# A change to a kernel

A Trainium2 kernel in Tile for eight cores. Each change is traced through the code before it is run; then its result is given, and at the end why.

## The reference

~~~python
import numpy as np
import jax
import jax.numpy as jnp
def _softmax(x, axis=-1):
    return jax.nn.softmax(x, axis=axis)
def _gelu(x):
    return jax.nn.gelu(x, approximate=True)
def _silu(x):
    return jax.nn.silu(x)
def _sigmoid(x):
    return jax.nn.sigmoid(x)
def _layernorm(x, axis=-1, eps=1e-05):
    m = jnp.mean(x, axis=axis, keepdims=True)
    v = jnp.var(x, axis=axis, keepdims=True)
    return (x - m) / jnp.sqrt(v + eps)
def _scatter_add(tgt, idx, src, axis=0):
    return tgt.at[idx].add(src)
def _segment_sum(src, seg, n):
    return jax.ops.segment_sum(src, seg, n)
kernel_name = 'mk_xattn_ffn_d1_seqx_r2_265ded'
def setup_float32(seed: int=0):
    np.random.seed(seed)
    _w = jnp.asarray
    def _rec_inputs():
        import jax
        import jax.numpy as jnp
        _rk = jax.random.key(0)
        x = -0.0003929 + 0.9999 * jax.random.normal(jax.random.fold_in(_rk, 1), (2, 2048, 512), jnp.float32)
        _lenS = 2048 - jax.random.randint(jax.random.fold_in(_rk, 7), (2,), 0, max(1, 2048 // 4) + 1, jnp.int32)
        _lenS2 = 77 - jax.random.randint(jax.random.fold_in(_rk, 8), (2,), 0, max(1, 77 // 4) + 1, jnp.int32)
        _ctx_768P = jax.random.normal(jax.random.fold_in(_rk, 11), (2, 16, 384), jnp.float32)
        _ctx_768c = jax.random.dirichlet(jax.random.fold_in(_rk, 511), 0.3 * jnp.ones((16,), jnp.float32), (2, 77))
        _ctx_768t = jnp.einsum('bsk,bkd->bsd', _ctx_768c, _ctx_768P)
        _ctx_768t = _ctx_768t * jax.lax.rsqrt(jnp.mean(jnp.square(_ctx_768t)) + 1e-12) * 0.953939
        ctx_768 = -0.00055796 + 0.999787 * (_ctx_768t + 0.3 * jax.random.normal(jax.random.fold_in(_rk, 611), (2, 77, 384), jnp.float32))
        return (x, ctx_768)
    x, ctx_768 = _rec_inputs()
    def _L0_xattn_setup():
        import jax, jax.numpy as jnp
        import numpy as np
        D = 512
        L = 384
        H = 16
        EPS = 1e-05
        def layer_norm(x, g, b):
            mu = jnp.mean(x, axis=-1, keepdims=True)
            var = jnp.var(x, axis=-1, keepdims=True)
            return (x - mu) * jax.lax.rsqrt(var + EPS) * g + b
        key = jax.random.key(0)
        ks = jax.random.split(key, 8)
        B, T, N = (4, 2048, 256)
        sq = lambda d: 1.0 / np.sqrt(d)
        return {'x': jax.random.normal(ks[0], (B, T, D), jnp.float32), 'xf': jax.random.normal(ks[1], (B, N, L), jnp.float32), 'norm_g': jnp.ones((D,), jnp.float32), 'norm_b': jnp.zeros((D,), jnp.float32), 'tnorm_g': jnp.ones((L,), jnp.float32), 'tnorm_b': jnp.zeros((L,), jnp.float32), 'Wq': jax.random.normal(ks[2], (D, D), jnp.float32) * sq(D), 'bq': jnp.zeros((D,), jnp.float32), 'Wk': jax.random.normal(ks[3], (L, D), jnp.float32) * sq(L), 'bk': jnp.zeros((D,), jnp.float32), 'Wv': jax.random.normal(ks[4], (L, D), jnp.float32) * sq(L), 'bv': jnp.zeros((D,), jnp.float32)}
    _L0_xattn_all = _L0_xattn_setup()
    _L0_xattn_in = {k: v for k, v in _L0_xattn_all.items() if k in ('norm_g', 'norm_b', 'tnorm_g', 'tnorm_b', 'Wq', 'bq', 'Wk', 'bk', 'Wv', 'bv')}
    del _L0_xattn_all
    def _L0_ffn_setup():
        import jax, jax.numpy as jnp
        import numpy as np
        D_MODEL, D_FF, RANK = (512, 2048, 128)
        B, S = (4, 2048)
        key = jax.random.key(0)
        ks = jax.random.split(key, 7)
        return {'x': jax.random.normal(ks[0], (B, S, D_MODEL), dtype=jnp.float32), 'U1': jax.random.normal(ks[1], (D_MODEL, RANK), dtype=jnp.float32) * 0.02, 'V1': jax.random.normal(ks[2], (RANK, D_FF), dtype=jnp.float32) * 0.02, 'b1': jnp.zeros((D_FF,), dtype=jnp.float32), 'U2': jax.random.normal(ks[3], (D_FF, RANK), dtype=jnp.float32) * 0.02, 'V2': jax.random.normal(ks[4], (RANK, D_MODEL), dtype=jnp.float32) * 0.02, 'b2': jnp.zeros((D_MODEL,), dtype=jnp.float32)}
    _L0_ffn_all = _L0_ffn_setup()
    _L0_ffn_in = {k: v for k, v in _L0_ffn_all.items() if k in ('U1', 'V1', 'b1', 'U2', 'V2', 'b2')}
    del _L0_ffn_all
    return {'x': x, 'ctx_768': ctx_768, 'L0_xattn_norm_g': _L0_xattn_in['norm_g'], 'L0_xattn_norm_b': _L0_xattn_in['norm_b'], 'L0_xattn_tnorm_g': _L0_xattn_in['tnorm_g'], 'L0_xattn_tnorm_b': _L0_xattn_in['tnorm_b'], 'L0_xattn_Wq': _L0_xattn_in['Wq'], 'L0_xattn_bq': _L0_xattn_in['bq'], 'L0_xattn_Wk': _L0_xattn_in['Wk'], 'L0_xattn_bk': _L0_xattn_in['bk'], 'L0_xattn_Wv': _L0_xattn_in['Wv'], 'L0_xattn_bv': _L0_xattn_in['bv'], 'L0_ffn_U1': _L0_ffn_in['U1'], 'L0_ffn_V1': _L0_ffn_in['V1'], 'L0_ffn_b1': _L0_ffn_in['b1'], 'L0_ffn_U2': _L0_ffn_in['U2'], 'L0_ffn_V2': _L0_ffn_in['V2'], 'L0_ffn_b2': _L0_ffn_in['b2']}
def reference_float32(x, ctx_768, L0_xattn_norm_g, L0_xattn_norm_b, L0_xattn_tnorm_g, L0_xattn_tnorm_b, L0_xattn_Wq, L0_xattn_bq, L0_xattn_Wk, L0_xattn_bk, L0_xattn_Wv, L0_xattn_bv, L0_ffn_U1, L0_ffn_V1, L0_ffn_b1, L0_ffn_U2, L0_ffn_V2, L0_ffn_b2):
    import jax
    import jax.numpy as jnp
    def _L0_xattn_ref(x, xf, norm_g, norm_b, tnorm_g, tnorm_b, Wq, bq, Wk, bk, Wv, bv):
        import jax, jax.numpy as jnp
        import numpy as np
        D = 512
        L = 384
        H = 16
        EPS = 1e-05
        def layer_norm(x, g, b):
            mu = jnp.mean(x, axis=-1, keepdims=True)
            var = jnp.var(x, axis=-1, keepdims=True)
            return (x - mu) * jax.lax.rsqrt(var + EPS) * g + b
        B, T, _ = x.shape
        N = xf.shape[1]
        hd = D // H
        xn = layer_norm(x, norm_g, norm_b)
        xfn = layer_norm(xf, tnorm_g, tnorm_b)
        q = (xn @ Wq + bq).reshape(B, T, H, hd)
        k = (xfn @ Wk + bk).reshape(B, N, H, hd)
        v = (xfn @ Wv + bv).reshape(B, N, H, hd)
        scores = jnp.einsum('bthd,bnhd->bhtn', q, k) / jnp.sqrt(jnp.float32(hd))
        w = jax.nn.softmax(scores, axis=-1)
        y = jnp.einsum('bhtn,bnhd->bthd', w, v).reshape(B, T, D)
        return y
    def _L0_ffn_ref(x, U1, V1, b1, U2, V2, b2):
        import jax, jax.numpy as jnp
        import numpy as np
        D_MODEL, D_FF, RANK = (512, 2048, 128)
        B, S = (4, 2048)
        P = jnp.einsum('bsd,dr->bsr', x, U1)
        H = jax.nn.gelu(jnp.einsum('bsr,rf->bsf', P, V1) + b1)
        Q = jnp.einsum('bsf,fr->bsr', H, U2)
        return jnp.einsum('bsr,rd->bsd', Q, V2) + b2
    x = x + _L0_xattn_ref(_layernorm(x, axis=-1), ctx_768, L0_xattn_norm_g, L0_xattn_norm_b, L0_xattn_tnorm_g, L0_xattn_tnorm_b, L0_xattn_Wq, L0_xattn_bq, L0_xattn_Wk, L0_xattn_bk, L0_xattn_Wv, L0_xattn_bv)
    x = x + _L0_ffn_ref(_layernorm(x, axis=-1), L0_ffn_U1, L0_ffn_V1, L0_ffn_b1, L0_ffn_U2, L0_ffn_V2, L0_ffn_b2)
    return x
_drawn_inputs = setup_float32
def setup_float32(seed=0):
    import zlib
    import numpy as np
    out = dict(_drawn_inputs(seed))
    spreads = {'L0_xattn_norm_g': (1.0, 0.2),
     'L0_xattn_norm_b': (0.0, 0.476),
     'L0_xattn_tnorm_g': (1.0, 0.2),
     'L0_xattn_tnorm_b': (0.0, 0.1),
     'L0_xattn_bq': (0.0, 0.476),
     'L0_xattn_bk': (0.0, 2.0),
     'L0_xattn_bv': (0.0, 0.1),
     'L0_ffn_b1': (0.0, 0.8),
     'L0_ffn_b2': (0.0, 0.8)}
    factors = {'L0_ffn_U1': 6.289, 'L0_ffn_V1': 6.251, 'L0_ffn_U2': 4.494, 'L0_ffn_V2': 4.735}
    for name, (base, spread) in spreads.items():
        noise = np.random.default_rng([zlib.crc32(name.encode()), seed]).standard_normal(out[name].shape)
        drawn = base * np.exp(spread * noise) if base else spread * noise
        out[name] = jnp.asarray(drawn.astype(out[name].dtype))
    for name, factor in factors.items():
        out[name] = (out[name] * factor).astype(out[name].dtype)
    return out
def setup_inputs():
    return {k: jnp.asarray(v).astype(jnp.bfloat16) for k, v in setup_float32(0).items()}
def reference(**inputs):
    out = reference_float32(**{k: v.astype(jnp.float32) for k, v in inputs.items()})
    return jax.tree.map(lambda v: v.astype(jnp.bfloat16), out)
~~~

## The kernel

This version passes the check below.

~~~python
import ml_dtypes
import numpy as np
import concourse.bass as bass
from concourse import mybir
from concourse.libnrt import PhysicalAddress, get_dma_mask_from_physical, logical_to_physical_core_id
BF = mybir.dt.bfloat16
F32 = mybir.dt.float32
AX = mybir.AxisListType
ALU = mybir.AluOpType
AF = mybir.ActivationFunctionType
ENG = mybir.EngineType
H, HD, N, D, L = 16, 32, 77, 512, 384
HN = H * N
NCH = 10
EPS = 1e-5
PAIRS = 2
TOK = 256
def input_shard_spec():
    return {"x": ("core_a", ("core_b", "hbm"), None), "ctx_768": ("core_a", None, None)}
def _route(arm):
    rank = arm.logical % 8
    root = logical_to_physical_core_id((arm.logical - rank) % 128, arm.node_id_4 & 1, trn_type="TRN2")
    return rank, PhysicalAddress.from_phys(root), get_dma_mask_from_physical(arm.pa.phys % 128, root)
def _arrivals(arm):
    me = arm.pa.phys % 128
    n = 0
    for r in range(1, 8):
        src = logical_to_physical_core_id((arm.logical + r) % 128, arm.node_id_4 & 1, trn_type="TRN2")
        n += bin(get_dma_mask_from_physical(src, me)).count("1")
    return n
def _chunk_heads(c):
    h0 = (128 * c) // N
    h1 = min((128 * c + 127) // N, H - 1)
    return h0, h1 - h0 + 1
def _consts():
    ident = np.eye(128, dtype=np.float32)
    vmask = np.zeros((128, 30), np.float32)
    sel = np.zeros((128, NCH * 128), np.float32)
    for c in range(NCH):
        h0, nh = _chunk_heads(c)
        for p in range(128):
            col = 128 * c + p
            if col < HN:
                vmask[p, 3 * c + col // N - h0] = 1.0
                sel[col // N, col] = -1.0
    rep = np.zeros((128, 3 * N), np.float32)
    for n in range(3 * N):
        rep[n % N, n] = 1.0
    early = np.concatenate([ident, vmask], axis=1)
    late = np.concatenate([sel, rep, np.ones((128, 1), np.float32)], axis=1)[0:N]
    return early.astype(ml_dtypes.bfloat16), late.astype(ml_dtypes.bfloat16)
GSPAN = [(0, 3), (2, 5), (4, 8), (7, 10)]
KW = 564
SEG = [(0, 6), (6, 12), (12, 16)]
def kernel(tc, ins, outs):
    nc = tc.nc
    out = outs[0]
    x = ins["x"]
    ctx = ins["ctx_768"]
    w = {k.replace("L0_xattn_", "").replace("L0_ffn_", "f_"): v for k, v in ins.items()}
    of = out.rearrange("b (c i p) d -> p (b c) i d", p=128, i=4)
    early, late = _consts()
    cst_d = nc.inline_tensor(early, name="kconsts")
    lat_d = nc.inline_tensor(late, name="kconsts2")
    with (
        tc.sbuf_pool(name="const", bufs=1) as cp,
        tc.sbuf_pool(name="work", bufs=2) as wp,
        tc.sbuf_pool(name="small", bufs=6) as sp,
        tc.psum_pool(name="pa", bufs=2) as pa_,
        tc.psum_pool(name="pd", bufs=2) as pd_,
        tc.psum_pool(name="py", bufs=4) as py,
    ):
        class Alternate:
            n = 0
            both = True
            def tile(self, shape, dt, tag, name="pt"):
                p = (pa_, pd_)[self.n % 2] if self.both else pa_
                self.n += 1
                return p.tile(shape, dt, tag=tag, name=name)
        pp = Alternate()
        x_sb = [cp.tile([128, D], BF, name=f"x{i}") for i in range(4)]
        vec1 = cp.tile([18, 128], BF, name="vec1")
        vec2 = cp.tile([16, 128], BF, name="vec2")
        where = {"norm_g": (vec1, 0), "norm_b": (vec1, 4), "tnorm_g": (vec1, 8), "tnorm_b": (vec1, 11), "bq": (vec1, 14), "f_b1": (vec2, 0)}
        def load_vec(eng, nm):
            v, r = where[nm]
            n = w[nm].shape[0] // 128
            eng.dma_start(out=v[r:r + n, :], in_=w[nm].rearrange("(a b) -> a b", b=128))
        ctx_sb = cp.tile([N, L], BF, name="ctx")
        cst = cp.tile([128, 158], BF, name="cst")
        ident = cst[:, 0:128]
        vmask = cst[:, 128:158]
        wk = cp.tile([128, 3, D], BF, name="wk")
        wq = cp.tile([128, 4, D], BF, name="wq")
        wv = cp.tile([128, 3, D], BF, name="wv")
        sel = cp.tile([128, NCH * 128], BF, name="sel")
        rep = cp.tile([N, 3 * N + 1], BF, name="rep")
        bk = cp.tile([1, D], BF, name="bk")
        bv = cp.tile([1, D], BF, name="bv")
        u1 = cp.tile([128, 4, 128], BF, name="u1")
        v1 = cp.tile([128, 2048], BF, name="v1")
        u2 = cp.tile([128, 16, 128], BF, name="u2")
        v2 = cp.tile([128, D], BF, name="v2")
        b2 = cp.tile([128, D], BF, name="b2")
        zero = cp.tile([128, D], BF, name="zero")
        mhalf = cp.tile([128, 3], F32, name="mhalf")
        ones = cp.tile([1, 128], BF, name="ones")
        kz = cp.tile([128, 4 * KW], BF, name="kz")
        xnT = [cp.tile([128, 4, TOK], BF, name=f"xnT{j}") for j in range(PAIRS)]
        xh = [cp.tile([128, D], BF, name=f"xh{i}") for i in range(4)]
        qTs = [cp.tile([128, 4, TOK], BF, name=f"qT{j}") for j in range(PAIRS)]
        ch = cp.tile([N, L], BF, name="ch")
        vblk = cp.tile([128, 30, HD + 1], BF, name="vblk")
        cT = cp.tile([128, 3, N], BF, name="cT")
        vs = cp.tile([N, D], BF, name="vs")
        vcol1 = cp.tile([128, 18], F32, name="vcol1")
        vcol2 = cp.tile([128, 16], F32, name="vcol2")
        x1 = [cp.tile([128, D], BF, name=f"x1_{i}") for i in range(4)]
        xb = [cp.tile([128, D], F32, name=f"xb{i}") for i in range(4)]
        mT = [cp.tile([128, TOK], BF, name=f"mT{j}") for j in range(PAIRS)]
        eT = [cp.tile([128, NCH, TOK], BF, name=f"eT{j}") for j in range(PAIRS)]
        b1z = cp.tile([128, 2048], BF, name="b1z")
        onesq = cp.tile([128, 128], BF, name="onesq")
        u1c = cp.tile([128, 4, 128], BF, name="u1c")
        mean = cp.tile([128, 128], BF, name="mean")
        x1T = [cp.tile([128, 4, 128], BF, name=f"x1T{i}") for i in range(4)]
        pr = [cp.tile([128, 128], BF, name=f"pr{i}") for i in range(4)]
        pT = [cp.tile([128, 128], BF, name=f"pT{i}") for i in range(4)]
        gT = [cp.tile([128, 16, 128], BF, name=f"g{i}") for i in range(4)]
        qF = [cp.tile([128, 128], BF, name=f"qF{i}") for i in range(4)]
        obuf = [cp.tile([128, D], BF, name=f"o{i}") for i in range(4)]
        recv = [cp.tile([128, 8, D], BF, name=f"recv{i}") for i in range(4)]
        def col(nm, k):
            v, r = where[nm]
            return (vcol1 if v is vec1 else vcol2)[:, r + k:r + k + 1]
        def loads():
            sy, ac, po = nc.sync, nc.scalar, nc.gpsimd
            def xl(eng, i):
                eng.dma_start(out=x_sb[i][:], in_=x[0, i * 128:(i + 1) * 128, :])
            xl(sy, 0)
            ac.dma_start(out=ctx_sb[:], in_=ctx[0])
            xl(sy, 1)
            ac.dma_start(out=cst[:], in_=cst_d[:, :])
            load_vec(sy, "norm_g")
            load_vec(sy, "norm_b")
            load_vec(ac, "tnorm_g")
            load_vec(ac, "tnorm_b")
            load_vec(po, "bq")
            po.dma_start(out=bk[:], in_=w["bk"].rearrange("(o d) -> o d", o=1))
            po.dma_start(out=wk[:], in_=w["Wk"].rearrange("(k p) d -> p k d", p=128))
            sy.dma_start(out=wq[:], in_=w["Wq"].rearrange("(k p) d -> p k d", p=128))
            xl(sy, 2)
            xl(sy, 3)
            load_vec(sy, "f_b1")
            sy.dma_start(out=wv[:], in_=w["Wv"].rearrange("(k p) d -> p k d", p=128))
            sy.dma_start(out=bv[:], in_=w["bv"].rearrange("(o d) -> o d", o=1))
            sy.dma_start(out=sel[0:H, :], in_=lat_d[0:H, 0:NCH * 128])
            sy.dma_start(out=rep[:], in_=lat_d[:, NCH * 128:NCH * 128 + 3 * N + 1])
            sy.dma_start(out=u1[:], in_=w["f_U1"].rearrange("(k p) r -> p k r", p=128))
            sy.dma_start(out=v1[:], in_=w["f_V1"][:, :])
            sy.dma_start(out=b2[:], in_=w["f_b2"][:].partition_broadcast(128))
            sy.dma_start(out=u2[:], in_=w["f_U2"].rearrange("(k p) r -> p k r", p=128))
            sy.dma_start(out=v2[:], in_=w["f_V2"][:, :])
        def setup():
            nc.vector.memset(zero[:], 0.0)
            nc.vector.memset(mhalf[:], -0.5)
            nc.vector.memset(ones[:], 1.0)
            nc.vector.memset(mean[:], -1.0 / D)
            nc.vector.memset(sel[:], 0.0)
            nc.vector.memset(kz[:], 0.0)
        def gelu_table():
            nc.scalar.activation(dummy[:], mhalf[:, 0:1], AF.Gelu_apprx_tanh)
        dummy = cp.tile([128, 1], F32, name="dummy")
        def setup2():
            nc.scalar.activation(dummy[:], mhalf[:, 0:1], AF.Exp)
            busy(10)
        def busy(n):
            wu = pp.tile([128, D], F32, tag="a", name="wu")
            for r in range(n):
                nc.tensor.matmul(wu[:], lhsT=zero[:, 0:128], rhs=zero[:], start=True, stop=True)
        def ln_stats(srcs, p, ab):
            n = len(srcs)
            st = sp.tile([128, 3, 6], F32, tag="st", name="st")
            mv = sp.tile([128, 3, 2], F32, tag="mv", name="mv")
            ve = sp.tile([128, 3], F32, tag="ve", name="ve")
            rs = sp.tile([128, 3], F32, tag="rs", name="rs")
            for i, src in enumerate(srcs):
                nc.vector.bn_stats(out=st[:p[i], i, :], in_=src)
            for i in range(n):
                nc.vector.bn_aggr(out=mv[:p[i], i, :], in_=st[:p[i], i, :])
            nc.vector.tensor_scalar(ve[:p[0], 0:n], mv[:p[0], 0:n, 1], ab[0], ab[1], op0=ALU.mult, op1=ALU.add)
            nc.gpsimd.tensor_tensor(rs[:p[0], 0:n], ve[:p[0], 0:n], mhalf[:p[0], 0:n], op=ALU.pow)
            return [(mv[:p[i], i, 0:1], rs[:p[i], i:i + 1]) for i in range(n)]
        def ln_apply(dst, src, mr, eng=None):
            mu, rs = mr
            (eng or nc.vector).tensor_scalar(dst, src, mu, rs, op0=ALU.subtract, op1=ALU.mult)
        XAB = (1.0 + EPS, EPS * EPS)
        def vectors1():
            vps = pp.tile([128, 1024], BF, tag="a")
            nc.tensor.transpose(vps[:, 0:18], vec1[:], ident[0:18, 0:18])
            nc.vector.tensor_copy(vcol1[:], vps[:, 0:18])
        def vectors2():
            vps = pp.tile([128, 1024], BF, tag="a")
            nc.tensor.transpose(vps[:, 0:16], vec2[:], ident[0:16, 0:16])
            nc.vector.tensor_copy(vcol2[:], vps[:, 0:16])
        def xT(j, act):
            for kk in range(2):
                ps = py.tile([128, 4, TOK], BF, tag="y", name="xps")
                for t in range(2):
                    for k in range(2):
                        nc.tensor.transpose(ps[:, k, t * 128:(t + 1) * 128], xh[2 * j + t][:, (2 * kk + k) * 128:(2 * kk + k + 1) * 128], ident)
                for k in range(2 * kk, 2 * kk + 2):
                    if kk in act:
                        nc.scalar.activation(xnT[j][:, k, :], ps[:, k % 2, :], AF.Identity, bias=col("norm_b", k), scale=col("norm_g", k))
                    else:
                        nc.vector.tensor_scalar(xnT[j][:, k, :], ps[:, k % 2, :], col("norm_g", k), col("norm_b", k), op0=ALU.mult, op1=ALU.add)
        def q_proj(j, g):
            ps = py.tile([128, TOK], F32, tag="y", name="qps")
            for k in range(4):
                nc.tensor.matmul(ps[:], lhsT=wq[:, k, g * 128:(g + 1) * 128], rhs=xnT[j][:, k, :], start=(k == 0), stop=(k == 3))
            nc.scalar.activation(qTs[j][:, g, :], ps[:], AF.Identity, bias=col("bq", g), scale=1.0)
        def ctx_T():
            cps = pp.tile([128, 8, 128], BF, tag="a")
            for k in range(3):
                nc.tensor.transpose(cps[:, k, 0:N], ch[:, k * 128:(k + 1) * 128], ident[0:N, 0:N])
            for k in range(3):
                nc.vector.tensor_scalar(cT[:, k, :], cps[:, k, 0:N], col("tnorm_g", k), col("tnorm_b", k), op0=ALU.mult, op1=ALU.add)
        def k_proj():
            kv = kz[:].rearrange("p (g c) -> p g c", c=KW)
            for gg in range(2):
                kps = py.tile([128, 4, 128], F32, tag="y", name="kps")
                for g in range(2):
                    nc.tensor.matmul(kps[:, g, 0:N], lhsT=bk[:, (2 * gg + g) * 128:(2 * gg + g + 1) * 128], rhs=ones[:, 0:N], start=(g == 0), stop=False, skip_group_check=True)
                for g in range(2):
                    for k in range(3):
                        nc.tensor.matmul(kps[:, g, 0:N], lhsT=wk[:, k, (2 * gg + g) * 128:(2 * gg + g + 1) * 128], rhs=cT[:, k, :], start=False, stop=(k == 2), skip_group_check=True)
                for h in range(4):
                    dst = kv[HD * h:HD * h + HD, 2 * gg:2 * gg + 2, N * h:N * h + N]
                    nc.scalar.copy(dst, kps[HD * h:HD * h + HD, 0:2, 0:N])
        def v_proj():
            vp = py.tile([128, D], F32, tag="y", name="vp")
            for k in range(3):
                nc.tensor.matmul(vp[0:N], lhsT=cT[:, k, :], rhs=wv[:, k, :], start=(k == 0), stop=False)
            nc.tensor.matmul(vp[0:N], lhsT=ones[:, 0:N], rhs=bv[:], start=False, stop=True)
            nc.scalar.copy(vs[:], vp[0:N])
        def v_blocks(half):
            ns = 15 - half
            rp = py.tile([128, D], F32, tag="y", name="rp")
            for q in range(5):
                c = 5 * half + q
                h0, _ = _chunk_heads(c)
                nh = min(3, H - h0)
                s = (128 * c) % N
                nc.tensor.matmul(rp[:, 96 * q:96 * q + 32 * nh], lhsT=rep[:, s:s + 128], rhs=vs[:, 32 * h0:32 * (h0 + nh)], start=True, stop=True)
            nc.vector.tensor_tensor(
                vblk[:, 15 * half:15 * half + ns, 0:HD], rp[:, 0:32 * ns].rearrange("p (h d) -> p h d", d=HD),
                vmask[:, 15 * half:15 * half + ns].unsqueeze(2).broadcast_to([128, ns, HD]), op=ALU.mult)
        last_exp = [None]
        mxs = {}
        def s_seg(j, t, q):
            a, b = SEG[q]
            if q == 0:
                mxs[j, t] = sp.tile([128, H], BF, tag="mx", name="mx")
            ps = pp.tile([128, 512], F32, tag="a")
            h = a
            while h < b:
                e = min(b, (h // 4 + 1) * 4)
                g = h // 4
                o = KW * g - 4 * N * g
                nc.tensor.matmul(ps[:, (h - a) * N:(e - a) * N], lhsT=qTs[j][:, g, t * 128:(t + 1) * 128], rhs=kz[:, o + h * N:o + e * N], start=True, stop=True)
                h = e
            nc.vector.reduce_max(out=mxs[j, t][:, a:b], in_=ps[:, 0:(b - a) * N].rearrange("p (h n) -> p h n", n=N), axis=AX.X)
        def max_T(j):
            mp = pp.tile([H, 1024], BF, tag="a")
            for t in range(2):
                nc.tensor.transpose(mp[:, t * 128:(t + 1) * 128], mxs[j, t][:], ident)
            nc.vector.tensor_copy(mT[j][0:H, :], mp[:, 0:TOK])
        def scores_exp(j, c0):
            ps = pp.tile([128, 2, TOK], F32, tag="a")
            for c in (c0, c0 + 1):
                o = ps[:, c - c0]
                first = True
                for g in range(4):
                    a, b = GSPAN[g]
                    if a <= c < b:
                        s = 512 * g + (c - 2 * g) * 128
                        nc.tensor.matmul(o, lhsT=kz[:, s:s + 128], rhs=qTs[j][:, g, :], start=first, stop=False)
                        first = False
                nc.tensor.matmul(o, lhsT=sel[:, c * 128:(c + 1) * 128], rhs=mT[j][:], start=False, stop=True)
            last_exp[0] = nc.scalar.activation(eT[j][:, c0:c0 + 2, :], ps[:], AF.Exp, scale=float(1.0 / np.sqrt(HD)))
        yps = {}
        def pv(i):
            j, t = i // 2, i % 2
            yp = yps[i] = [py.tile([128, 8, HD + 1], F32, tag="y", name=f"yp{hf}") for hf in range(2)]
            started = [False, False]
            for c in range(NCH):
                h0, nh = _chunk_heads(c)
                for hf in range(2):
                    a, b = max(h0, 8 * hf), min(h0 + nh, 8 * hf + 8)
                    if a >= b:
                        continue
                    last = (c == NCH - 1) if hf else (b == 8 and (128 * (c + 1) >= 8 * N))
                    nc.tensor.matmul(
                        yp[hf][:, a - 8 * hf:b - 8 * hf, :].rearrange("p h d -> p (h d)"),
                        lhsT=eT[j][:, c, t * 128:(t + 1) * 128],
                        rhs=vblk[:, 3 * c + a - h0:3 * c + b - h0, :].rearrange("p h d -> p (h d)"),
                        start=not started[hf], stop=last, skip_group_check=True)
                    started[hf] = True
        def recip(i):
            ri = sp.tile([128, H], F32, tag="ri", name="ri")
            for hf in range(2):
                nc.vector.reciprocal(out=ri[:, 8 * hf:8 * hf + 8].unsqueeze(2), in_=yps[i][hf][:, :, HD:HD + 1])
            return ri, wp.tile([128, H, HD], BF, tag="ys", name="ys")
        def scale(i, hf, ry):
            ri, ys = ry
            nc.vector.tensor_tensor(ys[:, 8 * hf:8 * hf + 8, :], yps[i][hf][:, :, 0:HD], ri[:, 8 * hf:8 * hf + 8].unsqueeze(2).broadcast_to([128, 8, HD]), op=ALU.mult)
        def resid(i, ry):
            (nc.gpsimd if i == 3 else nc.vector).tensor_tensor(x1[i][:], ry[1][:].rearrange("p h d -> p (h d)"), x_sb[i][:], op=ALU.add)
        def residual_bias(i):
            nc.gpsimd.tensor_tensor(xb[i][:], x1[i][:], b2[:], op=ALU.add)
        class Stats:
            def __init__(self, src):
                self.src = src
                self.st = sp.tile([128, 6], F32, tag="st1", name="st1")
                self.mv = sp.tile([128, 2], F32, tag="mv1", name="mv1")
                self.ve = sp.tile([128, 1], F32, tag="ve1", name="ve1")
                self.rs = sp.tile([128, 1], F32, tag="rs1", name="rs1")
            def bn(self):
                nc.vector.bn_stats(out=self.st[:], in_=self.src)
            def aggr(self):
                nc.vector.bn_aggr(out=self.mv[:], in_=self.st[:])
            def rstd(self):
                nc.vector.tensor_scalar(self.ve[:], self.mv[:, 1:2], 1.0, EPS, op0=ALU.mult, op1=ALU.add)
                nc.gpsimd.tensor_tensor(self.rs[:], self.ve[:], mhalf[:, 0:1], op=ALU.pow)
        hps = {}
        def center_u1():
            ps = pp.tile([128, 128], F32, tag="a", name="cps1")
            for k in range(4):
                nc.tensor.matmul(ps[:], lhsT=mean[:], rhs=u1[:, k, :], start=(k == 0), stop=(k == 3))
            nc.vector.tensor_tensor(u1c[:], u1[:], ps[:].unsqueeze(1).broadcast_to([128, 4, 128]), op=ALU.add)
        def x1_T(i, eng):
            ps = py.tile([128, 8, 128], BF, tag="y", name="hps")
            for k in range(4):
                nc.tensor.transpose(ps[:, k, :], x1[i][:, k * 128:(k + 1) * 128], ident)
            if eng is nc.scalar:
                nc.scalar.copy(x1T[i][:], ps[:, 0:4, :])
            else:
                nc.vector.tensor_copy(x1T[i][:], ps[:, 0:4, :])
        def p_mm(i, st):
            ps = py.tile([128, 128], F32, tag="y", name="pps")
            for k in range(4):
                nc.tensor.matmul(ps[:], lhsT=x1T[i][:, k, :], rhs=u1c[:, k, :], start=(k == 0), stop=(k == 3))
            nc.vector.tensor_scalar(pr[i][:], ps[:], st.rs[:], None, op0=ALU.mult)
        qps = {}
        def p_T(i):
            ps = py.tile([128, 1024], BF, tag="y", name="pTp")
            nc.tensor.transpose(ps[:, 0:128], pr[i][:], ident)
            nc.vector.tensor_copy(pT[i][:], ps[:, 0:128])
        hd = []
        def hidden_banks():
            pp.both = False
            for d in range(2):
                hd.append(pd_.tile([128, 4, 128], F32, tag="a", name=f"hd{d}"))
                nc.tensor.matmul(hd[d][:].rearrange("p a b -> p (a b)"), lhsT=zero[:, 0:128], rhs=zero[:], start=True, stop=True)
        def seed(q):
            nc.vector.tensor_copy(hd[q // 2][:], vcol2[:, 4 * q:4 * q + 4].unsqueeze(2).broadcast_to([128, 4, 128]))
        def v1_gelu(i, q, mode):
            hp = hd[q // 2] if mode == "D" else pp.tile([128, 4, 128], F32, tag="a", name="hp")
            for f in range(4 * q, 4 * q + 4):
                nc.tensor.matmul(hp[:, f % 4, :], lhsT=v1[:, f * 128:(f + 1) * 128], rhs=pT[i][:], start=(mode != "D"), stop=(mode != "T"), skip_group_check=(mode == "D"))
                if mode == "T":
                    nc.tensor.matmul(hp[:, f % 4, :], lhsT=b1z[:, f * 128:(f + 1) * 128], rhs=onesq[:], start=False, stop=True)
            if mode != "A":
                nc.scalar.activation(gT[i][:, 4 * q:4 * q + 4, :], hp[:], AF.Gelu_apprx_tanh)
            else:
                for f in range(4 * q, 4 * q + 4):
                    nc.scalar.activation(gT[i][:, f, :], hp[:, f % 4, :], AF.Gelu_apprx_tanh, bias=col("f_b1", f), scale=1.0)
        def u2_mm(i, q):
            if q == 0:
                qps[i] = py.tile([128, 128], F32, tag="y", name="qp")
            for f in range(4 * q, 4 * q + 4):
                nc.tensor.matmul(qps[i][:], lhsT=u2[:, f, :], rhs=gT[i][:, f, :], start=(f == 0), stop=(f == 15))
        def q_copy(i):
            nc.vector.tensor_copy(qF[i][:], qps[i][:])
        def v2_out(i):
            op = py.tile([128, D], F32, tag="y", name="op")
            nc.tensor.matmul(op[:], lhsT=qF[i][:], rhs=v2[:], start=True, stop=True)
            nc.vector.tensor_tensor(obuf[i][:], op[:], xb[i][:], op=ALU.add)
        with tc.collective(replica_groups=[list(range(8))], shared_outs=[r[:] for r in recv], sems=4) as cc:
            def send(i):
                for arm in tc.SwitchCoreId([ENG.Pool, ENG.SP], n=256):
                    rank, pa, mask = _route(arm)
                    if rank != 0:
                        cc.remote_dma(recv[i][:, rank, :], obuf[i][:], remote_sem=cc.sems[i], pid=pa.pnc, routing_id=pa.rid, dma_engine_mask=mask)
                    else:
                        if i == 0:
                            cc.wait_entry_barrier(synchronizes=[r[:] for r in recv])
                        cc.wait_inc(cc.sems[i], _arrivals(arm), acquire=[recv[i][:]])
                        nc.sync.dma_start(out=of[:, 0, i], in_=obuf[i][:])
                        nc.sync.dma_start(out=of[:, 1:8, i], in_=recv[i][:, 1:8])
            with tc.manual_schedule(engines={ENG.PE, ENG.Activation, ENG.DVE, ENG.Pool, ENG.SP}):
                setup()
                loads()
                setup2()
                n = ln_stats([x_sb[0][:], x_sb[1][:]], (128, 128), XAB)
                nk = ln_stats([ctx_sb[:]], (N,), (1.0, EPS))
                ln_apply(xh[0][:], x_sb[0][:], n[0])
                ln_apply(xh[1][:], x_sb[1][:], n[1])
                vectors1()
                ln_apply(ch[:], ctx_sb[:], nk[0])
                busy(2)
                xT(0, (0,))
                ctx_T()
                busy(3)
                q_proj(0, 0)
                q_proj(0, 1)
                n = ln_stats([x_sb[2][:], x_sb[3][:]], (128, 128), XAB)
                nc.gpsimd.tensor_copy(vblk[:, :, HD:HD + 1], vmask.unsqueeze(2))
                nc.gpsimd.memset(onesq[:], 1.0)
                nc.gpsimd.memset(b1z[:], 0.0)
                nc.gpsimd.dma_start(out=b1z[0:1, :], in_=w["f_b1"].rearrange("(o d) -> o d", o=1))
                for j in range(PAIRS):
                    nc.gpsimd.memset(mT[j][:], 0.0)
                k_proj()
                q_proj(0, 2)
                ln_apply(xh[2][:], x_sb[2][:], n[0])
                ln_apply(xh[3][:], x_sb[3][:], n[1])
                s_seg(0, 0, 0)
                q_proj(0, 3)
                xT(1, (0, 1))
                s_seg(0, 0, 1)
                s_seg(0, 0, 2)
                s_seg(0, 1, 0)
                s_seg(0, 1, 1)
                v_proj()
                s_seg(0, 1, 2)
                q_proj(1, 0)
                max_T(0)
                q_proj(1, 1)
                scores_exp(0, 0)
                q_proj(1, 2)
                v_blocks(0)
                v_blocks(1)
                q_proj(1, 3)
                center_u1()
                scores_exp(0, 2)
                s_seg(1, 0, 0)
                scores_exp(0, 4)
                s_seg(1, 0, 1)
                s_seg(1, 0, 2)
                scores_exp(0, 6)
                s_seg(1, 1, 0)
                s_seg(1, 1, 1)
                scores_exp(0, 8)
                s_seg(1, 1, 2)
                pv(0)
                pv(1)
                max_T(1)
                ra = recip(0)
                scale(0, 0, ra)
                scale(0, 1, ra)
                scores_exp(1, 0)
                rb = recip(1)
                resid(0, ra)
                sa = Stats(x1[0][:])
                scale(1, 0, rb)
                sa.bn()
                scale(1, 1, rb)
                sa.aggr()
                resid(1, rb)
                sa.rstd()
                scores_exp(1, 2)
                scores_exp(1, 4)
                x1_T(0, nc.scalar)
                sb = Stats(x1[1][:])
                sb.bn()
                scores_exp(1, 6)
                p_mm(0, sa)
                vectors2()
                sb.aggr()
                sb.rstd()
                scores_exp(1, 8)
                x1_T(1, nc.vector)
                gelu_table()
                p_T(0)
                F = (("D", "A", "T", "A"), ("T", "A", "D", "A"), ("D", "A", "D", "A"), ("D", "A", "D", "T"))
                hidden_banks()
                seed(0)
                p_mm(1, sb)
                pv(2)
                v1_gelu(0, 0, F[0][0])
                pv(3)
                v1_gelu(0, 1, F[0][1])
                residual_bias(0)
                residual_bias(1)
                rc = recip(2)
                scale(2, 0, rc)
                scale(2, 1, rc)
                resid(2, rc)
                p_T(1)
                rd = recip(3)
                scale(3, 0, rd)
                scale(3, 1, rd)
                resid(3, rd)
                sc = Stats(x1[2][:])
                sc.bn()
                sc.aggr()
                sc.rstd()
                sd = Stats(x1[3][:])
                seq = [(i, q) for i in range(4) for q in range(4)]
                for n, (i, q) in enumerate(seq):
                    if n + 2 < 16:
                        i2, q2 = seq[n + 2]
                        v1_gelu(i2, q2, F[i2][q2])
                    if n == 4:
                        seed(0)
                        v2_out(0)
                        send(0)
                    if n == 5:
                        p_T(2)
                        sd.bn()
                        sd.aggr()
                        sd.rstd()
                        residual_bias(2)
                        residual_bias(3)
                        seed(2)
                        x1_T(3, nc.vector)
                    if n == 7:
                        p_mm(3, sd)
                    u2_mm(i, q)
                    if q == 3:
                        q_copy(i)
                    if n == 3:
                        p_mm(2, sc)
                    if n == 7:
                        p_T(3)
                        seed(0)
                    if q == 0 and i > 1:
                        v2_out(i - 1)
                        send(i - 1)
                    if n == 0:
                        x1_T(2, nc.vector)
                        seed(2)
                    if n == 9:
                        seed(2)
                v2_out(3)
                send(3)
~~~

## The check

Each version is built for the chip and then run in the instruction-level simulator with its race detector on. The run must end, and the outputs must be finite and agree with the reference within bounds. A version can fail by a data race, a semaphore race, a deadlock, NaN or inf, wrong values, a read of memory that it has not written, or a refusal by the build. The simulator fills memory that was never written with NaN and refuses most reads of bytes that still belong to an earlier tile. Tile gives a tile its slot at its first write; tiles of one tag take their slots in the order in which the code first writes them, while other ready work may be reordered; a deadlock over slots is found when the kernel is built.

## Change 1, to the kernel above

~~~diff
--- before.py
+++ after.py
@@ -508,33 +508,38 @@
                 sc.rstd()
                 sd = Stats(x1[3][:])
                 seq = [(i, q) for i in range(4) for q in range(4)]
-                for n, (i, q) in enumerate(seq):
+                def v1_next(n):
                     if n + 2 < 16:
                         i2, q2 = seq[n + 2]
                         v1_gelu(i2, q2, F[i2][q2])
+                for n, (i, q) in enumerate(seq):
+                    if n not in (8, 9):
+                        v1_next(n)
                     if n == 4:
                         seed(0)
                         v2_out(0)
                         send(0)
                     if n == 5:
                         p_T(2)
+                        seed(2)
                         sd.bn()
+                        x1_T(3, nc.vector)
                         sd.aggr()
                         sd.rstd()
                         residual_bias(2)
                         residual_bias(3)
-                        seed(2)
-                        x1_T(3, nc.vector)
+                        seed(0)
                     if n == 7:
+                        v1_next(8)
                         p_mm(3, sd)
                     u2_mm(i, q)
                     if q == 3:
                         q_copy(i)
                     if n == 3:
                         p_mm(2, sc)
-                    if n == 7:
+                    if n == 8:
+                        v1_next(9)
                         p_T(3)
-                        seed(0)
                     if q == 0 and i > 1:
                         v2_out(i - 1)
                         send(i - 1)
~~~

### Trace

1. The diff, in order.
 - The top-of-loop `v1_gelu` becomes `v1_next(n)`, skipped for n = 8 and 9. It touches `hd`, tag "a" of `pa_`, `pT` and `gT`.
 - n = 5: `seed(2)` and `x1_T(3, nc.vector)` move earlier among the `sd` statistics. A `seed(0)` is added at the block's end, writing `hd[0]`.
 - n = 7: `v1_next(8)` runs before `p_mm(3, sd)`.
 - The second n = 7 block moves to n = 8, now `v1_next(9)` and `p_T(3)`. Its `seed(0)` is gone.

2. Does `v1_next` still cover every pair once? Entry m of `seq` is (m//4, m%4). Entries 0 and 1 are issued before the loop. Trips n = 0..7 issue m = 2..9 at the top, n = 7 then issues m = 10, n = 8 issues m = 11 after `u2_mm(2, 0)`, and n = 10..13 issue m = 12..15. Each m appears once. `u2_mm` reads m = 10 at n = 10 and m = 11 at n = 11, both after issue, so every `gT` block is written before its read.

3. Are the `pT` sources written first? `p_T(2)` at n = 5 precedes m = 8 at n = 6 and m = 10 at n = 7. `p_mm(3, sd)` at n = 7 writes `pr[3]`, `p_T(3)` at n = 8 writes `pT[3]`, and m = 12 reads it at n = 10. `x1_T(3)` at n = 5 writes `x1T[3]` before `p_mm(3)`. `sd.rs` is written at n = 5. These close by code order plus Tile's dependencies.

4. Do the tag "y" slots cycle? The new run is pTp(2), x1T(3) at n = 5; pps(3) at n = 7; qp(2), pTp(3), op(1) at n = 8. `qps[1]` is read by `q_copy(1)` at n = 7. With four slots, qp(2) is the only long-lived tile there, and each other tile is drained by a DVE instruction that follows its producer. A later tile waits only on an earlier drain already ahead of it in the DVE queue. No cycle appears. Tag "a" in `pa_` has two slots, each drained by the Gelu in the same call.

5. Which entries use the seeded banks? `F` gives mode "D" at (0,0), (1,2), (2,0), (2,2), (3,0), (3,2), that is m = 0, 6, 8, 10, 12, 14. `hd[q // 2]` makes m = 0, 8, 12 use `hd[0]` and m = 6, 10, 14 use `hd[1]`. Mode "D" issues its matmuls with `start=(mode != "D")`, hence False. The Trainium skill's PSUM page states that a matmul without `first_mm` adds where the bit is set, and that VectorE writes leave the bits alone. `hidden_banks` set the bits of each whole bank with a zero matmul at `start=True`. So every "D" entry adds to whatever the bank holds and needs a fresh `seed` since the previous use.

6. Is `hd[1]` fresh each time? `seed(2)` at the end of n = 0 serves m = 6 at n = 4. `seed(2)` at n = 5 serves m = 10, now at n = 7. `seed(2)` at n = 9 serves m = 14 at n = 12. The n = 5 seed comes after the n = 4 Gelu of m = 6, and the n = 9 seed after the Gelu of m = 10, with Tile ordering the accesses. `hd[1]` closes.

7. Is `hd[0]` fresh each time? The early `seed(0)` serves m = 0. At n = 4 `seed(0)` writes it, at n = 5 the added `seed(0)` writes the same bias again, and at n = 6 m = 8 adds `v1` times `pT[2]`. From n = 6 to n = 10 the only seed is `seed(2)` at n = 9, which targets `hd[1]`. The `seed(0)` that stood at n = 7, between m = 8 and m = 12, was removed; its replacement is on the wrong side of m = 8.

8. What does m = 12 then read? At n = 10 `hd[0]` holds bias + V1ᵀ·P2 for features 0..511. The matmuls add V1ᵀ·P3, so the Gelu receives bias + V1ᵀ·P2 + V1ᵀ·P3. `gT[3][:, 0:4, :]` is wrong in 4 of 16 feature blocks, for all 128 tokens of tile 3. It flows through `u2_mm(3, 0)`, `q_copy(3)` and `v2_out(3)` into `obuf[3]`. The contamination is another token's full hidden pre-activation, not rounding; the reference's factors raise U1, V1, U2 and V2 so that the FFN contributes visibly.

9. Could something else come first? The stale bytes belong to the same live `hd[0]` tile and were written, so no memory refusal follows. All accesses are ordered and the values stay finite. The extra DVE write of fp32 to PSUM has the form of the existing seeds, with a 4-byte dtype. The forecast is finite wrong values in the last token tile, on every schedule.

Verdict before the run: it gives wrong values (chance of passing: 3 in 100).

### Result

The version gave wrong values.

~~~text
AssertionError: relative error 2.469237e-01 > 2e-2
assert 0.24692367483161576 < 0.02
~~~

## Trying a fix

Steps 7 and 8 found this fault. The message's 2.469237e-01 is the whole output's relative error against the bound 2e-2, which fits the stale sum that m = 12 meets in `hd[0]`. A repair needs one `seed(0)` after the Gelu of m = 8 and before trip n = 10.

~~~diff
--- before.py
+++ after.py
@@ -529,5 +529,4 @@
                         residual_bias(2)
                         residual_bias(3)
-                        seed(0)
                     if n == 7:
                         v1_next(8)
@@ -541,4 +540,5 @@
                         v1_next(9)
                         p_T(3)
+                        seed(0)
                     if q == 0 and i > 1:
                         v2_out(i - 1)
~~~

`hd[0]` is seeded before m = 0, at n = 4 for m = 8, and at n = 8 for m = 12, each after the previous Gelu in code order. `hd[1]` keeps its seeds at n = 0, 5 and 9. The count of seeds is unchanged and no tile is added. The moved seed waits for the Gelu of m = 8, whose matmuls need only `pT[2]`, so no cycle over engines appears. A small risk remains that an unseen ordering fault was hidden. Chance of passing: 95 in 100.

The patched version passed the check.

The pass confirms that a `seed(0)` between m = 8 and m = 12 cures the fault; the patched version was not run on a chip. It gives up the change's early second `seed(0)`. That seed only rewrote the n = 4 bias, and its removal was not tested alone. The n = 7 block, where the seed stood before the change, would also lie between m = 8 and m = 12 (not run). "need only `pT[2]`" is false: those matmuls also read `v1` and add to the seed in `hd[0]`.

## Why change 1 failed

The Trainium skill's PSUM page states that a matmul without `first_mm` adds where the written bit is set, and that VectorE writes leave the bits alone. So each "D" use needs its own `seed` after the previous use. Before the change, the `seed(0)` behind `p_T(3)` at n = 7 stood between the two uses of `hd[0]` and protected the later one. A chip would be harmed too, by the same rule (not run).

The trace in hindsight. The forecast was right. Step 7 decided it: "From n = 6 to n = 10 the only seed is `seed(2)` at n = 9, which targets `hd[1]`." Step 8 followed the bytes to `obuf[3]`, but its "another token's full hidden pre-activation" is false: by its own formula the surplus is V1ᵀ·P2 alone, without the bias. Step 4's "qp(2) is the only long-lived tile there" is false for the run it lists: qp(1), first written at n = 4, is held past pTp(2), x1T(3) and pps(3) until `q_copy(1)` at n = 7. The other three of the four slots serve pTp(2), x1T(3) and pps(3) meanwhile, so no cycle follows. The recount agrees on which entries use each bank. The patched version keeps the moved `v1_next` calls and the reordered n = 5 statistics, so its pass supports, in the build and the simulator, the closings of steps 2, 3, 4 and 6 on `gT`, `pT`, the tag "y" slots and `hd[1]`.

To carry over. When a change moves the seeding of a PSUM bank that matmuls without `start` add to, list each bank's seeds and uses in issue order and check that each use has a seed between it and the previous use of that bank; here two seeds in a row before m = 8 left m = 12 with none.
